# A change to a kernel

A Trainium2 kernel in raw Bass. Each change is traced through the code before it is run; then its result is given, and at the end why.

## The inputs

The reference program's inputs, by name, type and shape:

~~~text
x: float32 [8, 256, 256]
ctx_1024: float32 [8, 120, 256]
g_xattn: float32 [1]
g_ffn: float32 [1]
L0_xattn_w_q: float32 [256, 1024]
L0_xattn_w_kv: float32 [256, 2048]
L0_xattn_w_out: float32 [1024, 256]
L0_xattn_b_out: float32 [256]
L0_ffn_W1: float32 [8, 1024, 256]
L0_ffn_W2: float32 [8, 256, 1024]
L0_ffn_Wr: float32 [8, 256]
~~~

## The kernel

This version passes the check below. Parts that the changes do not touch are left out, as marked.

~~~python
from contextlib import ExitStack
import numpy as np
import concourse.bass as bass
from concourse import mybir
ALU = mybir.AluOpType
ACT = mybir.ActivationFunctionType
AX = mybir.AxisListType
F32 = mybir.dt.float32
F16 = mybir.dt.float16
BF16 = mybir.dt.bfloat16
I32 = mybir.dt.int32
U32 = mybir.dt.uint32
P = 128
B, N, D = 8, 256, 256
# ... lines 15 to 17 left out
E, DFF = 8, 1024
# ... lines 19 to 48 left out
PRODUCT_ORDER = (("Awq", 4), ("Q3", 2), ("X2T", -1), ("Q1", 2), ("LG", -1), ("FE", -2), ("Ka", 2), ("Vb", 1), ("OT0a", 0),
                 ("MT1", 1), ("OT1b", 0), ("Kb", 2), ("A3", 2), ("OT0b", 0), ("Q2", 2), ("RK", -1), ("PJ1", 0),
                 ("FL", -30), ("XT", 3), ("PJ0", 0), ("Actx", 3), ("MT0", 2), ("Awk", 3), ("AM", 2), ("OT1a", 1),
                 ("Va", 2), ("Q0", 3),)
FULL_ORDER = (("Awq", 4), ("Q3", 2), ("X2T", -1), ("Q1", 2), ("LG", -1), ("FE", -2), ("Ka", 2), ("Vb", 1), ("OT0a", 0),
              ("MT1", 1), ("OT1b", 0), ("Kb", 2), ("A3", 2), ("OT0b", 0), ("Q2", 2), ("RK", -1), ("FL", -30),
              ("PJ1", 0), ("XT", 3), ("PJ0", 0), ("Actx", 3), ("MT0", 2), ("Awk", 3), ("AM", 2), ("OT1a", 1), ("Va", 2),
              ("Q0", 3),)
HIGH_ORDER = (("Q3", 1), ("Q1", 1), ("Ka", 1), ("Vb", 0), ("OT0a", -1), ("OT1b", -1), ("OT0b", -1), ("Kb", 1),
              ("Q2", 1), ("XT", 2), ("OT1a", 0), ("Va", 1), ("Q0", 2),)
FREE_ORDER = (("OT0b", -1), ("RK", -2), ("Q2", 1), ("PJ1", -1), ("XT", 2), ("PJ0", -1), ("Awk", 2), ("MT0", 1),
              ("AM", 1), ("OT1a", 0), ("Awq", 3), ("Va", 1), ("Q0", 2), ("Q3", 2), ("X2T", -1), ("Actx", 3), ("Q1", 2),
# ... lines 61 to 78 left out
        self.before = {}
# ... lines 80 to 114 left out
def build(nc, x, ctxT, wq, wkv, wo, bo, gx, gf, w1, w2, wr, out, xn2_dram, table, w1_dram):
    ctx = ExitStack()
    with ctx:
# ... lines 118 to 437 left out
        def _(pool):
# ... lines 439 to 504 left out
            def p_low(b, u, h):
                if not 0 <= b < B:
                    return
                g = UNITS * b + u
                pool.wait_ge(exp_done[h], g + 1)
                pool.tensor_tensor(pT[g % 2][:, 1, h, :], pT32[:, h, :], pT[g % 2][:, 0, h, :],
                                   ALU.subtract).then_inc(pT_low[h], 1)
            def residual(b, t):
                if not 0 <= b < B:
                    return
                pool.wait_ge(xres_in[t], 16 * (b + 1))
                if b == 0:
                    pool.wait_ge(tanh_done, 2)
                pool.tensor_tensor(xres[t][:], xres[t][:], bout[:], ALU.add).then_inc(xb_done[t], 1)
            def scatter(b, t):
# ... lines 520 to 528 left out
            def norm2_factors(b):
# ... lines 530 to 544 left out
            def split_low(q, i, k):
# ... lines 546 to 571 left out
            def find_rows(b, late):
# ... lines 573 to 589 left out
                    for i in range(NT):
                        pool.wait_ge(xn2_out[i], 16 * ((B if t else EARLY_B) + 1))
                if t >= XG:
                    pool.wait_ge(xs_full, t - XG + 1)
                pool.indirect_dma_start(out=xg[t % XG][:], out_offset=None, in_=xn2_dram[0:rows],
                                        in_offset=bass.IndirectOffsetOnAxis(row_of[:, t:t + 1], 0)).then_inc(xg_in[t % XG], 16)
            def add(t):
                rows = EARLY_B * N if t < EARLY else T + P
                if t in (0, EARLY):
                    for i in range(NT):
                        pool.wait_ge(x2_out[i], 16 * ((B if t else EARLY_B) + i))
                most = 16 * ((t + 1) // 2)
                if t in (1, 2):
                    pool.wait_ge(y_added[1 - t % 2], most)
                elif t:
                    if t in (3, EARLY):
                        pool.wait_ge(turns_done, 1 + (t == EARLY))
                    turn = pool.value_load(add_wait[0:1, t:t + 1], min_val=most - 16, max_val=most)
                    pool.wait_ge(y_added[1 - t % 2], turn)
                    pool.tensor_tensor(turn_over[:, t:t + 1], row_id[:], row_id[:], ALU.mult)
                if t >= 2:
                    pool.wait_ge(y_added[t % 2], 16 * (t // 2))
                pool.wait_ge(y_done, t + 1)
                pool.indirect_dma_start(out=out[0:rows], out_offset=bass.IndirectOffsetOnAxis(row_of[:, t:t + 1], 0),
                                        in_=yt[t % XG][:], in_offset=None, compute_op=ALU.add).then_inc(y_added[t % 2], 16)
            def tile_gather(b, t):
                if b == B - 1:
                    gather(t)
# ... lines 618 to 673 stand in the diff
                add(t)
        @block.scalar
        def _(act):
            act.dma_start(tg[:, 0:1], gx.unsqueeze(0).to_broadcast((P, 1))).then_inc(small_in, 16)
            act.dma_start(tg[:, 1:2], gf.unsqueeze(0).to_broadcast((P, 1))).then_inc(small_in, 16)
            act.dma_start(bout[:], bo.unsqueeze(0).to_broadcast((P, D))).then_inc(small_in, 16)
            act.dma_start(wrs[:], wr).then_inc(small_in, 16)
            def tanh_gates(b):
                if b == 0:
                    act.wait_ge(small_in, 64)
                    nc.scalar.activation(tg[:], tg[:], ACT.Tanh).then_inc(tanh_done, 1)
            def load_silu(b):
                if b == B - 1:
                    nc.scalar.activation(amax[:, 0:1], logit_scale[:], ACT.Silu)
            def weight_high(b, i, j):
                if b:
                    return
                lo, hi = PIECES[i][j]
                act.wait_ge(up_done[min(i, 3)], 1 if i < 3 else i - 2)
                nc.scalar.activation(half(i, 0, lo, hi), RAWS[i][:, :, lo:hi], ACT.Copy,
                                     scale=up[:, i:i + 1]).then_inc(w_high[i][j], 1)
            def bank_full(name, b):
                act.wait_ge(job_full, JOBS.fulled(name, b))
                return j_bank[JOBS.bank(name, b)]
            def x_high(b):
                if not 0 < b < B:
                    return
                if b > 1:
# ... lines 702 to 705 left out
            def k_high(b, i):
                if not 0 <= b < B:
                    return
                if b >= 2:
                    act.wait_ge(st_full, UNITS * (b - 2) + 2 * i + 2)
                src = bank_full("K" + "ab"[i], b)
                nc.scalar.activation(kT[b % 2][:, 0, 4 * i:4 * i + 4, :], src[:, 0:4 * M].rearrange("p (c m) -> p c m", m=M),
                                     ACT.Copy, scale=DOWN_KV).then_inc(job_high, 1)
            def v_high(b, i):
                if not 0 <= b < B:
                    return
                if b >= 2:
                    act.wait_ge(av_full, 2 * (UNITS * (b - 2) + 2 * i + 2))
                src = bank_full("V" + "ab"[i], b)
                nc.scalar.activation(v[b % 2][:, 0, 8 * i:8 * i + 8, 0:DH], src[0:M, :].rearrange("p (h d) -> p h d", d=DH),
                                     ACT.Copy, scale=DOWN_KV).then_inc(job_high, 1)
            def q_high(b, q):
                if not 0 <= b < B:
                    return
                if b >= 2:
                    act.wait_ge(st_full, UNITS * (b - 2) + 2 * (q // 2) + 2)
                src = bank_full(f"Q{q}", b)
                nc.scalar.activation(qT[b % 2][:, 0, 2 * q:2 * q + 2, :], src[:].rearrange("p (c n) -> p c n", c=2),
                                     ACT.Copy, scale=DOWN_Q).then_inc(job_high, 1)
            def o_high(b, t, i):
                if not 0 <= b < B:
                    return
                if b:
                    act.wait_ge(job_full, JOBS.fulled(f"PJ{t}", b - 1))
                src = bank_full(f"OT{t}" + "ab"[i], b)
                nc.scalar.activation(oT[t][:, 0, 4 * i:4 * i + 4, :], src[:].rearrange("p (c n) -> p c n", c=4),
                                     ACT.Copy).then_inc(job_high, 1)
            def exps(b, u, h):
# ... lines 739 to 752 left out
            def gate_ratio(b):
# ... lines 754 to 772 left out
            def norm2(b):
# ... lines 774 to 782 left out
            def weight_sum(q, i):
                if not 0 <= q < E:
                    return
                act.wait_ge(stage_in[i], 16 * (q + 1))
                if q or i:
                    act.wait_ge(amc_done, 2 * q + i)
                nc.scalar.activation(w2_part(E - 1, 1, 0, 2048), stage[i][:], ACT.Abs,
                                     accum_out=amc[:, 2 * q + i:2 * q + i + 1]).then_inc(amc_done, 1)
# ... lines 791 to 802 left out
            def weight_diagonals(q):
# ... lines 804 to 813 left out
            def split_high(q, i, k):
# ... lines 815 to 846 left out
                nc.scalar.activation(xsT[par][:, 0].rearrange("p k n -> p (k n)"), s_bank[par][:, 0:D],
                                     ACT.Copy, scale=UP_X).then_inc(xs_high, 1)
            def later(sem, t, a):
                count = t * 2 + a + 1 if isinstance(t, int) else act.to_reg(t * 2 + a + 1)
                act.wait_ge(tables_done, 1 if isinstance(t, int) and t < EARLY else 2)
                act.wait_ge(sem, count)
            def hidden(t, a, par):
                early = isinstance(t, int) and t < 2
                free = None if early else t * 2 + a - 3 if isinstance(t, int) else act.to_reg(t * 2 + a - 3)
                later(z_full, t, a)
                if not early:
                    act.wait_ge(h_low, free)
                elif t == 0 and a == 0:
                    act.wait_ge(st_full, UNITS * (B - 1))
                    act.wait_ge(max_full, 4 * (B - 1))
                    act.wait_ge(av_full, 2 * UNITS * (B - 1))
                cols = slice(512 * a, 512 * a + 512)
                nc.scalar.activation(hf[par][:, cols], z_bank[a][:], ACT.Silu,
                                     scale=z_scale[:, bass.ds(t, 1)]).then_inc(silu_done, 1)
                used = None if early else t - 1 if isinstance(t, int) else act.to_reg(t - 1)
                later(silu_done, t, a)
                if not early:
                    act.wait_ge(y_full, used)
                nc.scalar.activation(hT[par][:, 0, 4 * a:4 * a + 4, :], hf[par][:, cols].rearrange("p (c n) -> p c n", c=4),
                                     ACT.Copy, scale=h_scale[:, bass.ds(t, 1)]).then_inc(h_high, 1)
            def tile_high(b, t):
                if b == B - 1:
                    xs_part(t, t % 2)
# ... lines 875 to 890 stand in the diff
                split_high(p, 1, 0)
                k_high(p + 1, 0)
                v_high(p, 1)
                weight_high(p, 3, 1)
                o_high(p - 1, 0, 0)
                exps(p, 1, 0)
# ... lines 897 to 956 stand in the diff
                for a in range(2):
                    hidden(t, a, par)
            run_tiles(act, step)
        @block.vector
        def _(dve):
            chain = Chain(dve, dve_chain)
            for i in range(2):
                for h in range(2):
                    nc.vector.memset(v[i][:, h, :, DH:DH + 1], 1.0 - h).then_inc(zero_done, 1)
            for i in range(2):
                nc.vector.memset(nmp[i][:], 0.0).then_inc(zero_done, 1)
            nc.vector.memset(exp_bias[:], LN_UP_P).then_inc(zero_done, 1)
            nc.vector.memset(x2[1][:], 0.0).then_inc(spare_zero, 1)
            def constants(b):
                if b:
                    return
                dve.wait_ge(ident_done, IDENT)
                nc.vector.tensor_copy(identb[:], ident[:]).then_inc(zero_done, 1)
                for i in range(2):
                    chain.link(nc.vector.memset(entry[i][:], 0.0))
                chain.link(nc.vector.tensor_copy(base[0][:], seg[:]))
            def x_stats(b, part):
                if b:
                    return
                if part == 0:
                    dve.wait_ge(xin_in, 16)
                    src, t0, n, done = xin, 0, NT, stats0_done
# ... lines 984 to 1085 left out
            def v_low(b, i):
                if not 0 <= b < B:
                    return
                src = bank_high("V" + "ab"[i], b)
                low(v[b % 2][:, 1, 8 * i:8 * i + 8, 0:DH], src[0:M, :].rearrange("p (h d) -> p h d", d=DH),
                    v[b % 2][:, 0, 8 * i:8 * i + 8, 0:DH], DOWN_KV, job_free)
            def q_low(b, q):
                if not 0 <= b < B:
                    return
                src = bank_high(f"Q{q}", b)
                low(qT[b % 2][:, 1, 2 * q:2 * q + 2, :], src[:].rearrange("p (c n) -> p c n", c=2),
                    qT[b % 2][:, 0, 2 * q:2 * q + 2, :], DOWN_Q, job_free)
            def o_low(b, t, i):
                if not 0 <= b < B:
                    return
                src = bank_high(f"OT{t}" + "ab"[i], b)
                low(oT[t][:, 1, 4 * i:4 * i + 4, :], src[:].rearrange("p (c n) -> p c n", c=4), oT[t][:, 0, 4 * i:4 * i + 4, :],
                    1.0, job_free)
            def max_rows(b, hf):
                if not 0 <= b < B:
                    return
                if b:
                    dve.wait_ge(st_full, UNITS * (b - 1) + 2 * hf + 2)
                src = bank_full(f"MT{hf}", b)
                nc.vector.tensor_copy(mT[:, hf, :], src[:, 0:N]).then_inc(job_free, 1)
            def add_residual(b, t):
# ... lines 1112 to 1125 left out
            def norm2_rows(b):
                if not 0 <= b < B:
                    return
                if b:
                    dve.wait_ge(job_full, JOBS.fulled("LG", b - 1))
                src = bank_full("X2T", b)
                nc.vector.tensor_copy(xn2T[:].rearrange("p t k n -> p (t k n)"), src[:]).then_inc(job_free, 1)
            def weight_scales(q):
                if not 0 <= q < E:
                    return
                power, up2, src = pw12[:, :, q], upw[q % 2][:], bank_full("AM", q)
                nc.vector.tensor_reduce(power, src[:, 0:2 * (P + 1)].rearrange("p (i n) -> p i n", i=2), AX.X, ALU.max).then_inc(job_free, 1)
                dve.wait_ge(job_free, JOBS.freed("AM", q))
                chain.link(nc.vector.tensor_scalar(power.bitcast(U32), power.bitcast(U32), EXPONENT, None, ALU.bitwise_and))
                nc.vector.tensor_scalar(up2.bitcast(I32), power.bitcast(I32), -1.0, UP_W_OVER, ALU.mult, ALU.add).then_inc(upw_done, 1)
            def slots(b):
                if not 0 <= b < B:
                    return
                src = bank_full("RK", b)
                chain.link(nc.vector.tensor_tensor(slot_e[:], src[:, 0:2 * E].rearrange("p (t e) -> p t e", t=NT),
                                                   base[b % 2][:].unsqueeze(1).to_broadcast([P, NT, E]), ALU.add))
                nc.vector.tensor_tensor(base[1 - b % 2][:], src[:, 2 * E:3 * E], base[b % 2][:], ALU.add).then_inc(job_free, 1)
            def choose(b):
# ... lines 1149 to 1169 left out
            def route(b):
# ... lines 1171 to 1177 left out
                with nc.allow_low_precision(reason="slots are whole numbers below 2^24"):
# ... lines 1179 to 1185 left out
            def split_low(q, i, k):
# ... lines 1187 to 1194 left out
            def row_max(b, c):
# ... lines 1196 to 1213 left out
            def norm_o(b, u, t):
# ... lines 1215 to 1228 left out
            def count_tiles(b, late, stage):
                if b != (EARLY_B, B)[late] - 1:
                    return
                (count_of_each, count_before, place_tiles)[stage](b, late)
# ... lines 1233 to 1262 left out
            def tile_experts(b, late):
# ... lines 1264 to 1271 left out
            def add_turns(b, late):
# ... lines 1273 to 1289 left out
            def tile_scales(b, late, stage):
                if b != B - 1:
                    return
                (expert_scales, up_scales, down_scales)[stage](late)
# ... lines 1294 to 1313 left out
            def row_ids(b, late):
                if b != (EARLY_B, B)[late] - 1:
                    return
                src, c = bank_full(FOUND[late], b), part(late)
                nc.vector.tensor_copy(row_of[:, c], src[:, 0:c.stop - c.start]).then_inc(rows_done, 1)
                nc.vector.tensor_copy(gate_y[:, c], src[:, 64:64 + c.stop - c.start]).then_inc(job_free, 1)
            def tile_gates(b, late):
                if b != B - 1:
                    return
                c = part(late)
                dve.wait_ge(job_free, JOBS.freed(FOUND[late], (EARLY_B, B)[late] - 1))
                nc.vector.tensor_tensor(gate_y[:, c], gate_y[:, c], y_scale[:, c], ALU.mult).then_inc(tables_done, 1)
            def xs_rest(t, par):
                dve.wait_ge(xs_high, t + 1)
                nc.vector.scalar_tensor_tensor(out=xsT[par][:, 1].rearrange("p k n -> p (k n)"), in0=s_bank[par][:, 0:D],
                                               scalar=UP_X, in1=xsT[par][:, 0].rearrange("p k n -> p (k n)"), op0=ALU.mult,
                                               op1=ALU.subtract).then_inc(xs_low, 1)
            def h_split(t, a, par):
                dve.wait_ge(h_high, t * 2 + a + 1)
                nc.vector.scalar_tensor_tensor(out=hT[par][:, 1, 4 * a:4 * a + 4, :],
                                               in0=hf[par][:, 512 * a:512 * a + 512].rearrange("p (c n) -> p c n", c=4),
                                               scalar=h_scale[:, bass.ds(t, 1)], in1=hT[par][:, 0, 4 * a:4 * a + 4, :],
                                               op0=ALU.mult, op1=ALU.subtract).then_inc(h_low, 1)
            def y_gated(t, buf):
                dve.wait_ge(y_full, t + 1)
                if t >= XG:
                    dve.wait_ge(y_added[t % 2], 16 * ((t - XG) // 2 + 1))
                nc.vector.tensor_scalar(yt[buf][:], y_place(t), gate_y[:, bass.ds(t, 1)], None,
                                        ALU.mult).then_inc(y_done, 1)
            def tile_low(b, t):
                if b == B - 1:
                    xs_rest(t, t % 2)
            def tile_h_low(b, t, a):
                if b == B - 1:
                    h_split(t, a, t % 2)
# ... lines 1349 to 1476 stand in the diff
                for a in range(2):
                    h_split(t, a, par)
                y_gated(t - 1, (TILES - 2) % XG if last else (buf - 2) % XG)
            run_tiles(dve, step)
            y_gated(TILES - 1, (TILES - 1) % XG)
        @block.tensor
        def _(pe):
            pe.wait_ge(ident_done, IDENT)
            def three(out, lhs, rhs):
                n = len(lhs)
                for i in range(n):
                    for a, c in ((0, 0), (0, 1), (1, 0)):
                        ins = pe.matmul(out, lhs[i](a), rhs[i](c), start=(i == 0 and a + c == 0),
                                        stop=(i == n - 1 and a == 1))
                return ins
            def plain(out, lhs, rhs):
                for i in range(len(lhs)):
                    ins = pe.matmul(out, lhs[i], rhs[i], start=(i == 0), stop=(i == len(lhs) - 1))
                return ins
            def bank_free(name, b):
                if (name, b) in JOBS.before:
                    pe.wait_ge(job_free, JOBS.freed(*JOBS.before[name, b]))
                return j_bank[JOBS.bank(name, b)]
            def filler(n):
                for _ in range(n):
                    pe.matmul(o_bank[:, 0:P], onesb[:], onesb[:], start=True, stop=True)
            def spare(name, b, n):
                if b != B - 1:
                    return
                dst = bank_free(name, b)
                for _ in range(n):
                    pe.matmul(dst[:, 0:P], onesb[:], onesb[:], start=True, stop=True)
# ... lines 1509 to 1538 left out
            def v_product(b, i):
# ... lines 1540 to 1573 left out
            def o_T(b, t, i):
# ... lines 1575 to 1582 left out
            def max_T(b, hf):
                if not 0 <= b < B:
                    return
                dst = bank_free(f"MT{hf}", b)
                pe.wait_ge(max_read, 4 * b + 2 * hf + 2)
                for t in range(NT):
                    ins = pe.matmul(dst[:, t * P:(t + 1) * P], nmp[hf][:, t, :], identb[:], start=True, stop=True)
                ins.then_inc(job_full, 1)
# ... lines 1591 to 1606 left out
            def out_product(b, t, i):
# ... lines 1608 to 1621 left out
            def norm2_T(b):
# ... lines 1623 to 1631 left out
            def logits(b):
# ... lines 1633 to 1642 left out
            def ranks(b):
# ... lines 1644 to 1653 left out
            def row_scores(b, n):
# ... lines 1655 to 1672 left out
            def col_scores(b, u):
# ... lines 1674 to 1694 left out
            def values(b, u, t):
# ... lines 1696 to 1711 left out
            def find_T(b, late):
# ... lines 1713 to 1739 left out
                        pe.wait_ge(exp_done[h], UNITS * B)
                for q in range(4):
                    c = (4 * a + q) * P
                    ins = three(z_bank[a][:, q * P:(q + 1) * P],
                                [lambda p, kc=kc: w1_tile[buf][:, p, kc, c:c + P] for kc in range(KC)],
                                [lambda p, kc=kc: xsT[par][:, p, kc, :] for kc in range(KC)])
                ins.then_inc(z_full, 1)
            def down_product(e, t, par):
                pe.wait_ge(h_low, t * 2 + 2)
                if t == LISTED + 1:
                    pe.wait_ge(job_free, JOBS.n_free)
                if t:
                    pe.wait_ge(y_done, t - 1 if t > LISTED else t)
                ins = three(y_place(t), [lambda a, fc=fc: hT[par][:, a, fc, :] for fc in range(FC)],
                            [lambda a, fc=fc: w2s[:, bass.ds(e, 1), a, fc, :].rearrange("p e d -> p (e d)") for fc in range(FC)])
                ins.then_inc(y_full, 1)
            def tile_T(b, t):
                if b == B - 1:
                    rows_T(t, t % 2, t % XG, t // XG)
            def tile_up(b, t, a):
                if b == B - 1:
                    up_half(t, a, t % 2, t % XG, t // XG)
            def tile_down(b, t):
                if b != B - 1:
                    return
                if t == 0:
                    pe.wait_ge(experts_done, 1)
                    pe.wait_ge(norm_done, 2 * UNITS * B)
# ... lines 1768 to 1861 stand in the diff
                e_before = expert(t - 1) if t == LISTED else last_expert[0]
                last_expert[0] = expert(t)
                if not last:
                    rows_T(t + 1, 1 - par, buf, before)
                for a in range(2):
                    up_half(t, a, par, t % XG, t // XG)
                down_product(e_before, t - 1, 1 - par)
            run_tiles(pe, step)
            down_product(last_expert[0], TILES - 1, (TILES - 1) % 2)
INPUTS = ("x", "ctxT", "wq", "wkv", "wo", "bo", "gx", "gf", "w1", "w2", "wr")
def kernel(x, ctx_1024, g_xattn, g_ffn, L0_xattn_w_q, L0_xattn_w_kv, L0_xattn_w_out, L0_xattn_b_out, L0_ffn_W1, L0_ffn_W2,
           L0_ffn_Wr):
    import concourse.bacc as bacc
    from concourse.bass_utils import run_bass_kernel_spmd
    def rows(a, k):
        return np.asarray(a).reshape(k, P, -1).transpose(1, 0, 2)
    layout = {
        "x": np.asarray(x).reshape(T, D),
        "ctxT": np.asarray(ctx_1024).reshape(B * M, KC, P).transpose(2, 1, 0),
        "wq": rows(L0_xattn_w_q, KC),
        "wkv": rows(L0_xattn_w_kv, KC),
        "wo": rows(L0_xattn_w_out, IC),
        "bo": np.asarray(L0_xattn_b_out),
        "gx": np.asarray(g_xattn),
        "gf": np.asarray(g_ffn),
        "w1": np.asarray(L0_ffn_W1).reshape(E, DFF, KC, P).transpose(0, 3, 2, 1),
        "w2": np.asarray(L0_ffn_W2).reshape(E, D, FC, P).transpose(0, 3, 2, 1),
        "wr": np.asarray(L0_ffn_Wr).reshape(E, KC, P).transpose(2, 1, 0),
# ... lines 1890 to 1900 left out
~~~

## The check

Each version is built for the chip and then run in the instruction-level simulator with its race detector on. The run must end, and the outputs must be finite and agree with the reference within bounds. A version can fail by a data race, a semaphore race, a deadlock, NaN or inf, wrong values, a read of memory that it has not written, or a refusal by the build. The simulator fills memory that was never written with NaN and refuses most reads of bytes that still belong to an earlier tile.

## Change 1, to the kernel above

~~~diff
--- before.py
+++ after.py
@@ -618,56 +618,83 @@
             def tile_add(b, t):
                 if b == B - 1:
                     add(t)
-            for p in range(-8, B + 3):
+            for p in range(-8, 0):
                 p_low(p + 6, 2, 1)
                 scatter(p + 4, 1)
                 norm2_factors(p + 5)
                 p_low(p + 6, 3, 0)
-                tile_add(p + 4, 2)
                 p_low(p + 6, 3, 1)
-                find_rows(p + 4, 0)
                 split_low(p + 7, 0, 1)
-                tile_gather(p + 6, 2)
                 split_low(p + 7, 0, 3)
                 norm_factors(p + 8, 0)
                 p_low(p + 7, 0, 0)
-                tile_add(p + 1, 4)
-                find_rows(p + 4, 1)
-                tile_gather(p + 6, 3)
-                tile_add(p + 4, 3)
-                tile_add(p + 1, 5)
                 p_low(p + 7, 0, 1)
-                tile_gather(p + 7, 0)
-                tile_gather(p + 7, 1)
-                tile_gather(p + 4, 9)
-                tile_add(p + 5, 0)
                 constants(p + 8)
                 split_low(p + 7 if p else E, 1, 2)
-                tile_add(p, 7)
                 split_low(p + 7 if p else E, 1, 3)
                 p_low(p + 7, 1, 0)
-                tile_gather(p + 6, 4)
                 p_low(p + 7, 1, 1)
-                tile_gather(p + 1, 12)
-                tile_add(p + 1, 6)
-                tile_gather(p + 1, 13)
-                tile_add(p - 3, 8)
                 norm_factors(p + 8, 1)
-                tile_gather(p + 5, 6)
-                tile_gather(p + 5, 7)
-                tile_gather(p + 4, 10)
                 weight_low(p + 8, 0, 0)
                 residual(p + 6, 1)
-                tile_gather(p + 6, 5)
-                tile_add(p + 5, 1)
                 residual(p + 6, 0)
                 norm_factors(p + 7, 2)
                 p_low(p + 7, 2, 0)
-                split_low(E - 1 if p == 0 else E, 1, 2)
-                split_low(E - 1 if p == 0 else E, 1, 3)
-                tile_gather(p + 5, 8)
                 scatter(p + 5, 0)
-                tile_gather(p + 2, 11)
+            p_low(6, 2, 1)
+            scatter(4, 1)
+            norm2_factors(5)
+            p_low(6, 3, 0)
+            p_low(6, 3, 1)
+            find_rows(4, 0)
+            split_low(7, 0, 1)
+            split_low(7, 0, 3)
+            p_low(7, 0, 0)
+            p_low(7, 0, 1)
+            tile_gather(7, 0)
+            tile_gather(7, 1)
+            p_low(7, 1, 0)
+            p_low(7, 1, 1)
+            residual(6, 1)
+            residual(6, 0)
+            p_low(7, 2, 0)
+            split_low(7, 1, 2)
+            split_low(7, 1, 3)
+            scatter(5, 0)
+            p_low(7, 2, 1)
+            scatter(5, 1)
+            norm2_factors(6)
+            p_low(7, 3, 0)
+            p_low(7, 3, 1)
+            tile_gather(7, 2)
+            tile_gather(7, 3)
+            tile_gather(7, 4)
+            residual(7, 1)
+            tile_gather(7, 5)
+            residual(7, 0)
+            scatter(6, 0)
+            scatter(6, 1)
+            norm2_factors(7)
+            tile_add(7, 0)
+            tile_gather(7, 6)
+            tile_gather(7, 7)
+            tile_add(7, 1)
+            tile_gather(7, 8)
+            scatter(7, 0)
+            scatter(7, 1)
+            tile_add(7, 2)
+            find_rows(7, 1)
+            tile_add(7, 3)
+            tile_gather(7, 9)
+            tile_gather(7, 10)
+            tile_gather(7, 11)
+            tile_add(7, 4)
+            tile_add(7, 5)
+            tile_gather(7, 12)
+            tile_add(7, 6)
+            tile_gather(7, 13)
+            tile_add(7, 7)
+            tile_add(7, 8)
             for t in range(LISTED - 1, TILES):
                 if t + XG + 1 < TILES:
                     gather(t + XG + 1)
@@ -875,16 +902,12 @@
             def tile_hidden(b, t, a):
                 if b == B - 1:
                     hidden(t, a, t % 2)
-            for p in range(-2, B + 21):
-                tile_hidden(p - 1, 0, 0)
+            for p in range(-2, 6):
                 norm2(p - 2)
-                tile_hidden(p - 14, 8, 0)
                 split_high(p, 1, 1)
                 weight_high(p + 1, 1, 0)
-                tile_hidden(p - 2, 2, 1)
                 q_high(p + 1, 3)
                 weight_max(p + 1, 3)
-                tile_hidden(p - 1, 0, 1)
                 exps(p, 0, 0)
                 q_high(p + 1, 1)
                 exps(p, 0, 1)
@@ -897,60 +920,114 @@
                 o_high(p - 1, 1, 1)
                 norm_x(p + 2)
                 exps(p, 1, 1)
-                tile_hidden(p - 21, 9, 1)
                 weight_high(p + 1, 1, 1)
-                tile_high(p - 8, 6)
                 weight_high(p + 1, 2, 0)
                 o_high(p - 1, 0, 1)
-                tile_high(p - 2, 4)
-                tile_hidden(p - 8, 4, 1)
                 k_high(p + 1, 1)
                 gate_ratio(p - 2)
-                tile_high(p - 21, 10)
                 weight_high(p, 4, 0)
                 weight_high(p, 4, 1)
-                tile_high(p - 1, 2)
-                tile_hidden(p - 13, 7, 1)
                 tanh_gates(p - 1)
                 q_high(p + 1, 2)
                 exps(p, 2, 0)
                 exps(p, 2, 1)
                 weight_sum(p + 1, 0)
                 x_high(p + 2)
-                tile_hidden(p - 8, 5, 0)
-                tile_hidden(p - 3, 3, 0)
                 weight_sum(p + 1, 1)
                 weight_diagonals(p + 1)
                 exps(p, 3, 0)
-                tile_hidden(p - 1, 1, 0)
                 weight_high(p + 1, 3, 0)
-                tile_hidden(p - 1, 1, 1)
                 weight_max(p + 2, 1)
-                tile_high(p, 0)
-                tile_hidden(p - 10, 6, 1)
                 exps(p, 3, 1)
-                tile_high(p - 13, 9)
-                tile_hidden(p - 10, 7, 0)
                 weight_high(p + 2, 0, 0)
                 weight_high(p + 2, 2, 1)
                 split_high(p + 1, 0, 0)
-                tile_high(p, 1)
-                tile_high(p - 1, 3)
-                tile_hidden(p - 19, 8, 1)
-                load_silu(p)
                 o_high(p, 1, 0)
                 v_high(p + 1, 0)
-                tile_hidden(p - 20, 9, 0)
-                tile_hidden(p - 1, 2, 0)
                 split_high(p + 1, 0, 1)
-                tile_hidden(p - 6, 3, 1)
-                tile_high(p - 5, 5)
                 q_high(p + 2, 0)
-                tile_hidden(p - 8, 5, 1)
-                tile_high(p - 9, 8)
-                tile_high(p - 8, 7)
-                tile_hidden(p - 8, 6, 0)
-                tile_hidden(p - 7, 4, 0)
+            norm2(4)
+            split_high(6, 1, 1)
+            q_high(7, 3)
+            exps(6, 0, 0)
+            q_high(7, 1)
+            exps(6, 0, 1)
+            split_high(6, 1, 0)
+            k_high(7, 0)
+            v_high(6, 1)
+            o_high(5, 0, 0)
+            exps(6, 1, 0)
+            o_high(5, 1, 1)
+            exps(6, 1, 1)
+            o_high(5, 0, 1)
+            k_high(7, 1)
+            gate_ratio(4)
+            q_high(7, 2)
+            exps(6, 2, 0)
+            exps(6, 2, 1)
+            weight_diagonals(7)
+            exps(6, 3, 0)
+            exps(6, 3, 1)
+            split_high(7, 0, 0)
+            o_high(6, 1, 0)
+            v_high(7, 0)
+            split_high(7, 0, 1)
+            norm2(5)
+            split_high(7, 1, 1)
+            exps(7, 0, 0)
+            exps(7, 0, 1)
+            split_high(7, 1, 0)
+            v_high(7, 1)
+            o_high(6, 0, 0)
+            exps(7, 1, 0)
+            o_high(6, 1, 1)
+            exps(7, 1, 1)
+            o_high(6, 0, 1)
+            gate_ratio(5)
+            exps(7, 2, 0)
+            exps(7, 2, 1)
+            exps(7, 3, 0)
+            tile_high(7, 0)
+            exps(7, 3, 1)
+            tile_high(7, 1)
+            load_silu(7)
+            o_high(7, 1, 0)
+            tile_hidden(7, 0, 0)
+            norm2(6)
+            tile_hidden(7, 0, 1)
+            o_high(7, 0, 0)
+            o_high(7, 1, 1)
+            o_high(7, 0, 1)
+            gate_ratio(6)
+            tile_high(7, 2)
+            tile_hidden(7, 1, 0)
+            tile_hidden(7, 1, 1)
+            tile_high(7, 3)
+            tile_hidden(7, 2, 0)
+            norm2(7)
+            tile_hidden(7, 2, 1)
+            tile_high(7, 4)
+            gate_ratio(7)
+            tile_hidden(7, 3, 0)
+            tile_high(7, 5)
+            tile_hidden(7, 3, 1)
+            tile_hidden(7, 4, 0)
+            tile_high(7, 6)
+            tile_hidden(7, 4, 1)
+            tile_hidden(7, 5, 0)
+            tile_hidden(7, 5, 1)
+            tile_high(7, 7)
+            tile_hidden(7, 6, 0)
+            tile_high(7, 8)
+            tile_hidden(7, 6, 1)
+            tile_hidden(7, 7, 0)
+            tile_hidden(7, 7, 1)
+            tile_high(7, 9)
+            tile_hidden(7, 8, 0)
+            tile_hidden(7, 8, 1)
+            tile_hidden(7, 9, 0)
+            tile_hidden(7, 9, 1)
+            tile_high(7, 10)
             def step(t, par, buf, before, last):
                 if not last:
                     xs_part(t + 1, 1 - par)
@@ -1349,128 +1426,184 @@
             def tile_gated(b, t):
                 if b == B - 1:
                     y_gated(t, t % XG)
-            for p in range(-3, B + 25):
+            for p in range(-3, 6):
                 x_stats(p + 3, 0)
-                tile_scales(p, 0, 0)
                 first_context(p + 1, 1)
-                tile_h_low(p - 6, 3, 0)
                 o_low(p - 1, 0, 1)
-                tile_low(p - 7, 6)
                 slots(p - 2)
                 out_scale(p - 1)
-                tile_scales(p, 0, 1)
-                tile_low(p - 3, 5)
                 route(p - 2)
-                tile_h_low(p - 24, 9, 0)
                 q_low(p + 1, 2)
-                tile_experts(p - 8, 1)
                 norm_o(p, 1, 0)
-                tile_h_low(p - 1, 0, 1)
                 weight_max(p + 3, 2)
                 row_max(p + 1, 1)
-                tile_scales(p, 0, 2)
                 add_residual(p - 1, 1)
-                tile_scales(p - 21, 1, 0)
-                tile_h_low(p - 22, 8, 0)
                 x_low(p + 2)
-                tile_low(p - 21, 8)
-                tile_gates(p, 0)
                 add_residual(p - 1, 0)
-                tile_low(p - 1, 2)
-                count_tiles(p - 7, 1, 2)
-                tile_h_low(p - 1, 1, 0)
-                tile_h_low(p - 1, 1, 1)
-                tile_h_low(p - 6, 3, 1)
                 weight_low(p + 1, 2, 0)
-                tile_h_low(p - 7, 5, 0)
-                count_tiles(p - 2, 0, 0)
                 attn_scales(p + 2, 1)
-                tile_h_low(p - 9, 6, 0)
                 norm_o(p, 1, 1)
                 weight_low(p, 3, 0)
-                count_tiles(p - 2, 0, 1)
-                count_tiles(p - 2, 0, 2)
                 first_context(p + 2, 0)
                 max_rows(p + 1, 0)
                 weight_low(p, 4, 0)
                 x_stats(p + 2, 1)
                 weight_max(p + 3, 0)
                 weight_scales(p + 1)
-                tile_scales(p - 21, 1, 1)
                 weight_low(p + 1, 1, 0)
                 weight_low(p + 1, 2, 1)
-                count_tiles(p - 6, 1, 0)
-                count_tiles(p - 6, 1, 1)
-                tile_low(p, 0)
                 score_scale(p + 2)
                 norm_o(p, 2, 0)
                 row_max(p + 1, 2)
-                tile_low(p, 1)
                 norm_o(p, 2, 1)
                 weight_low(p, 4, 1)
-                tile_gated(p - 3, 2)
                 split_low(p + 1, 0, 0)
                 o_low(p, 1, 0)
-                tile_gated(p - 24, 8)
-                tile_gated(p - 1, 0)
                 attn_scales(p + 3, 2)
                 v_low(p + 1, 0)
-                tile_h_low(p, 0, 0)
                 norm_o(p, 3, 0)
                 q_low(p + 2, 0)
-                tile_low(p - 1, 3)
-                tile_h_low(p - 1, 2, 0)
                 split_low(p + 1, 0, 2)
-                tile_gated(p - 23, 7)
                 q_low(p + 2, 3)
                 weight_max(p + 2, 4)
-                tile_low(p - 21, 9)
                 x_stats(p + 1, 2)
                 norm2_rows(p - 1)
-                tile_low(p - 9, 7)
-                tile_h_low(p - 21, 7, 0)
                 weight_low(p, 3, 1)
-                tile_gated(p - 21, 6)
                 attn_scales(p + 3, 0)
                 norm_o(p, 3, 1)
-                tile_gated(p - 1, 1)
                 q_low(p + 2, 1)
-                tile_h_low(p - 11, 6, 1)
-                tile_h_low(p - 6, 4, 0)
                 choose(p - 1)
                 row_max(p + 1, 3)
-                row_ids(p - 2, 0)
-                tile_experts(p - 2, 0)
                 k_low(p + 2, 0)
-                tile_h_low(p - 6, 4, 1)
                 v_low(p + 1, 1)
                 o_low(p, 0, 0)
-                tile_h_low(p - 22, 8, 1)
-                row_ids(p - 22, 1)
                 constants(p + 3)
                 norm_o(p + 1, 0, 0)
                 split_low(p + 1, 1, 1)
-                tile_h_low(p - 1, 2, 1)
-                tile_h_low(p - 21, 7, 1)
-                tile_h_low(p - 24, 9, 1)
-                tile_h_low(p - 7, 5, 1)
-                tile_gates(p - 23, 1)
-                add_turns(p - 24, 1)
-                tile_low(p - 25, 10)
                 o_low(p, 1, 1)
                 attn_scales(p + 2, 3)
                 max_rows(p + 1, 1)
                 split_low(p + 1, 1, 0)
                 row_max(p + 2, 0)
                 norm_o(p + 1, 0, 1)
-                tile_gated(p - 7, 4)
-                tile_low(p - 1, 4)
-                add_turns(p - 1, 0)
                 weight_low(p + 2, 1, 1)
                 k_low(p + 2, 1)
-                tile_gated(p - 6, 3)
-                tile_scales(p - 22, 1, 2)
-                tile_gated(p - 10, 5)
+            o_low(5, 0, 1)
+            slots(4)
+            route(4)
+            q_low(7, 2)
+            norm_o(6, 1, 0)
+            row_max(7, 1)
+            add_residual(5, 1)
+            add_residual(5, 0)
+            count_tiles(4, 0, 0)
+            norm_o(6, 1, 1)
+            count_tiles(4, 0, 1)
+            count_tiles(4, 0, 2)
+            max_rows(7, 0)
+            weight_scales(7)
+            norm_o(6, 2, 0)
+            row_max(7, 2)
+            norm_o(6, 2, 1)
+            split_low(7, 0, 0)
+            o_low(6, 1, 0)
+            v_low(7, 0)
+            norm_o(6, 3, 0)
+            split_low(7, 0, 2)
+            norm2_rows(5)
+            norm_o(6, 3, 1)
+            choose(5)
+            row_max(7, 3)
+            row_ids(4, 0)
+            tile_experts(4, 0)
+            v_low(7, 1)
+            o_low(6, 0, 0)
+            norm_o(7, 0, 0)
+            split_low(7, 1, 1)
+            o_low(6, 1, 1)
+            max_rows(7, 1)
+            split_low(7, 1, 0)
+            norm_o(7, 0, 1)
+            tile_scales(7, 0, 0)
+            o_low(6, 0, 1)
+            slots(5)
+            tile_scales(7, 0, 1)
+            route(5)
+            norm_o(7, 1, 0)
+            tile_scales(7, 0, 2)
+            add_residual(6, 1)
+            tile_gates(7, 0)
+            add_residual(6, 0)
+            norm_o(7, 1, 1)
+            tile_low(7, 0)
+            norm_o(7, 2, 0)
+            tile_low(7, 1)
+            norm_o(7, 2, 1)
+            o_low(7, 1, 0)
+            tile_h_low(7, 0, 0)
+            norm_o(7, 3, 0)
+            norm2_rows(6)
+            norm_o(7, 3, 1)
+            choose(6)
+            o_low(7, 0, 0)
+            o_low(7, 1, 1)
+            o_low(7, 0, 1)
+            slots(6)
+            route(6)
+            tile_h_low(7, 0, 1)
+            add_residual(7, 1)
+            add_residual(7, 0)
+            tile_low(7, 2)
+            tile_h_low(7, 1, 0)
+            tile_h_low(7, 1, 1)
+            tile_gated(7, 0)
+            tile_low(7, 3)
+            tile_h_low(7, 2, 0)
+            norm2_rows(7)
+            tile_gated(7, 1)
+            choose(7)
+            tile_h_low(7, 2, 1)
+            tile_low(7, 4)
+            add_turns(7, 0)
+            slots(7)
+            route(7)
+            tile_low(7, 5)
+            tile_gated(7, 2)
+            tile_h_low(7, 3, 0)
+            tile_h_low(7, 3, 1)
+            count_tiles(7, 1, 0)
+            count_tiles(7, 1, 1)
+            tile_h_low(7, 4, 0)
+            tile_h_low(7, 4, 1)
+            tile_gated(7, 3)
+            tile_low(7, 6)
+            count_tiles(7, 1, 2)
+            tile_h_low(7, 5, 0)
+            tile_h_low(7, 5, 1)
+            tile_gated(7, 4)
+            tile_experts(7, 1)
+            tile_h_low(7, 6, 0)
+            tile_low(7, 7)
+            tile_gated(7, 5)
+            tile_h_low(7, 6, 1)
+            tile_scales(7, 1, 0)
+            tile_low(7, 8)
+            tile_scales(7, 1, 1)
+            tile_low(7, 9)
+            tile_h_low(7, 7, 0)
+            tile_gated(7, 6)
+            tile_h_low(7, 7, 1)
+            tile_h_low(7, 8, 0)
+            tile_h_low(7, 8, 1)
+            row_ids(7, 1)
+            tile_scales(7, 1, 2)
+            tile_gated(7, 7)
+            tile_gates(7, 1)
+            tile_h_low(7, 9, 0)
+            tile_gated(7, 8)
+            tile_h_low(7, 9, 1)
+            add_turns(7, 1)
+            tile_low(7, 10)
             def step(t, par, buf, before, last):
                 if not last:
                     xs_rest(t + 1, 1 - par)
@@ -1768,94 +1901,134 @@
                     for k in range(4):
                         pe.wait_ge(w2_low[k], E)
                 down_product(expert(t), t, t % 2)
-            for p in range(-4, B + 35):
+            for p in range(-4, 6):
                 attn_maxima(p + 4, 2)
-                tile_down(p - 1, 1)
                 values(p, 3, 0)
-                tile_T(p - 1, 5)
                 q_product(p + 2, 3)
                 norm2_T(p - 1)
                 q_product(p + 2, 1)
-                tile_up(p - 1, 2, 1)
                 values(p, 3, 1)
                 row_scores(p + 1, 3)
                 logits(p - 1)
-                find_T(p - 2, 0)
                 k_product(p + 2, 0)
                 v_product(p + 1, 1)
                 o_T(p, 0, 0)
-                tile_T(p - 13, 8)
-                tile_up(p - 15, 7, 1)
                 col_scores(p + 1, 1)
                 max_T(p + 1, 1)
-                tile_up(p - 8, 4, 0)
                 values(p + 1, 0, 0)
-                tile_up(p - 1, 3, 0)
                 o_T(p, 1, 1)
-                tile_up(p - 1, 3, 1)
-                tile_up(p - 14, 7, 0)
                 k_product(p + 2, 1)
-                tile_up(p - 9, 5, 0)
                 attn_maxima(p + 2, 3)
-                tile_up(p, 1, 1)
                 row_scores(p + 2, 0)
-                tile_T(p - 15, 9)
                 values(p + 1, 0, 1)
                 o_T(p, 0, 1)
                 q_product(p + 2, 2)
-                tile_T(p - 8, 6)
                 col_scores(p + 1, 2)
-                tile_T(p - 8, 7)
                 row_scores(p + 2, 1)
-                tile_down(p - 7, 2)
                 ranks(p - 1)
                 out_product(p, 1, 0)
                 values(p + 1, 1, 0)
-                tile_up(p - 13, 6, 0)
                 out_product(p, 1, 1)
                 x_T(p + 3)
-                tile_down(p - 35, 8)
-                tile_up(p - 13, 6, 1)
                 out_product(p, 0, 0)
-                tile_T(p - 35, 10)
-                tile_T(p, 2)
                 out_product(p, 0, 1)
-                tile_T(p, 3)
-                tile_down(p, 0)
-                tile_up(p - 8, 4, 1)
                 attn_maxima(p + 3, 0)
-                spare("OT1a", p + 1, 18)
                 values(p + 1, 1, 1)
-                tile_up(p - 30, 9, 0)
-                find_T(p - 30, 1)
-                tile_down(p - 29, 6)
                 col_scores(p + 1, 3)
-                tile_up(p - 29, 8, 1)
                 row_scores(p + 2, 2)
-                tile_T(p + 1, 0)
                 max_T(p + 2, 0)
-                tile_T(p + 1, 1)
-                tile_up(p, 2, 0)
-                tile_up(p - 27, 8, 0)
-                tile_down(p - 8, 3)
-                tile_down(p - 13, 5)
                 attn_maxima(p + 3, 1)
-                tile_T(p, 4)
-                spare("OT1a", p + 1, 44)
                 values(p + 1, 2, 0)
                 weight_maxima(p + 2)
-                tile_up(p + 1, 0, 0)
                 o_T(p + 1, 1, 0)
-                tile_down(p - 34, 7)
                 v_product(p + 2, 0)
-                tile_up(p + 1, 0, 1)
-                tile_down(p - 12, 4)
-                tile_up(p - 34, 9, 1)
-                tile_up(p - 9, 5, 1)
                 values(p + 1, 2, 1)
-                tile_up(p + 1, 1, 0)
                 q_product(p + 3, 0)
                 col_scores(p + 2, 0)
+            values(6, 3, 0)
+            norm2_T(5)
+            values(6, 3, 1)
+            row_scores(7, 3)
+            logits(5)
+            find_T(4, 0)
+            v_product(7, 1)
+            o_T(6, 0, 0)
+            col_scores(7, 1)
+            max_T(7, 1)
+            values(7, 0, 0)
+            o_T(6, 1, 1)
+            values(7, 0, 1)
+            o_T(6, 0, 1)
+            col_scores(7, 2)
+            ranks(5)
+            out_product(6, 1, 0)
+            values(7, 1, 0)
+            out_product(6, 1, 1)
+            out_product(6, 0, 0)
+            out_product(6, 0, 1)
+            spare('OT1a', 7, 18)
+            values(7, 1, 1)
+            col_scores(7, 3)
+            tile_T(7, 0)
+            tile_T(7, 1)
+            spare('OT1a', 7, 44)
+            values(7, 2, 0)
+            tile_up(7, 0, 0)
+            o_T(7, 1, 0)
+            tile_up(7, 0, 1)
+            values(7, 2, 1)
+            tile_up(7, 1, 0)
+            values(7, 3, 0)
+            norm2_T(6)
+            values(7, 3, 1)
+            logits(6)
+            o_T(7, 0, 0)
+            o_T(7, 1, 1)
+            tile_up(7, 1, 1)
+            o_T(7, 0, 1)
+            ranks(6)
+            out_product(7, 1, 0)
+            out_product(7, 1, 1)
+            out_product(7, 0, 0)
+            tile_T(7, 2)
+            out_product(7, 0, 1)
+            tile_T(7, 3)
+            tile_down(7, 0)
+            tile_up(7, 2, 0)
+            tile_T(7, 4)
+            tile_down(7, 1)
+            tile_T(7, 5)
+            norm2_T(7)
+            tile_up(7, 2, 1)
+            logits(7)
+            tile_up(7, 3, 0)
+            tile_up(7, 3, 1)
+            ranks(7)
+            tile_down(7, 2)
+            tile_up(7, 4, 0)
+            tile_T(7, 6)
+            tile_T(7, 7)
+            tile_up(7, 4, 1)
+            tile_down(7, 3)
+            tile_up(7, 5, 0)
+            tile_up(7, 5, 1)
+            tile_down(7, 4)
+            tile_T(7, 8)
+            tile_up(7, 6, 0)
+            tile_up(7, 6, 1)
+            tile_down(7, 5)
+            tile_up(7, 7, 0)
+            tile_up(7, 7, 1)
+            tile_T(7, 9)
+            tile_up(7, 8, 0)
+            tile_down(7, 6)
+            tile_up(7, 8, 1)
+            tile_up(7, 9, 0)
+            find_T(7, 1)
+            tile_down(7, 7)
+            tile_up(7, 9, 1)
+            tile_down(7, 8)
+            tile_T(7, 10)
             pe.wait_ge(experts_done, 2)
             last_expert = [None]
             def step(t, par, buf, before, last):
~~~

### Trace

1. The hunks, in order.
 - Pool: `for p in range(-8, B + 3)` becomes `range(-8, 0)` without tile calls, followed by straight calls. It touches `pT`, `xres`, `xg`, `yt`, `row_of`, `y_added` and `xg_in`.
 - Activation: `range(-2, B + 21)` becomes `range(-2, 6)` plus straight calls. It touches `kT`, `v`, `qT`, `oT`, `hf`, `hT`, `stage`, `amc`, `job_high`, `amc_done` and `silu_done`.
 - Vector: `range(-3, B + 25)` becomes `range(-3, 6)` plus straight calls. It touches `job_free`, `upw_done`, `tables_done`, `y_done` and `h_low`.
 - Tensor: `range(-4, B + 35)` becomes `range(-4, 6)` plus straight calls. It touches the job banks, `z_bank`, `job_full`, `z_full` and `y_full`.
 No shape, buffer or PSUM bank is new. The question for each hunk is whether the straight list holds every call that did work in the removed trips, in a safe order.

2. Pool, kept loop, p = -8..-1. The removed `tile_add` and `tile_gather` calls run only when `b == B - 1`, which is 7. The largest argument is `tile_gather(p + 7, 0)` at p = -1, giving 6, so none did work. The removed `split_low(E - 1 if p == 0 else E, ...)` passes E there. Other `split_low` bodies use `0 <= q < E`-style bounds, but Pool's own body is left out. Trip 0 later gives `split_low(7, 1, 2)` and `(7, 1, 3)` after `p_low(7, 2, 0)`, as before.

3. Pool, straight part.
 - p = 0 by the old body: `p_low(6,2,1)`, `scatter(4,1)`, `norm2_factors(5)`, `p_low(6,3,0)`, `p_low(6,3,1)`, `find_rows(4,0)`, two splits, `p_low(7,0,*)`, gathers 0 and 1, `p_low(7,1,*)`, `residual(6,1)`, `residual(6,0)`, `p_low(7,2,0)`, splits, `scatter(5,0)`. The new list agrees.
 - p = 1 gives gathers 2, 3, 4, `residual(7,1)`, gather 5, `residual(7,0)`, `scatter(6,0)`; it agrees.
 - p = 3 gives `scatter(7,1)`, add 2, `find_rows(7,1)`, add 3, gathers 9 and 10. p = 5 gives gather 11. p = 6 gives adds 4 and 5, gather 12, add 6, gather 13. p = 7 gives add 7 and p = 10 gives add 8. All agree.
 - `norm_factors(7, 2)` of p = 0 is absent. Its body is left out, so it cannot be judged here. The Vector partner `x_stats` returns on `if b:`, which fits an omission.

4. Does the early part depend on EARLY_B? The list uses `find_rows(4, 0)`, `count_tiles(4, 0, ...)` and `row_ids(4, 0)`, which fits EARLY_B = 5. The constant is left out. All engines agree on 4, so nothing contradicts it.

5. Activation, trip p = 6 by the old body: `norm2(4)`, `split_high(6,1,1)`, `q_high(7,3)`, `exps(6,0,0)`, `q_high(7,1)`, `exps(6,0,1)`, `split_high(6,1,0)`, `k_high(7,0)`, `v_high(6,1)`, `o_high(5,0,0)`, `exps(6,1,0)`, `o_high(5,1,1)`, `exps(6,1,1)`, `o_high(5,0,1)`, `k_high(7,1)`, `gate_ratio(4)`, `q_high(7,2)`, `exps(6,2,0)`, `exps(6,2,1)`. The new list agrees so far. Next the old body has `weight_sum(p + 1, 0)`, `x_high(p + 2)`, `weight_sum(p + 1, 1)`, `weight_diagonals(p + 1)`. The new list goes from `exps(6, 2, 1)` straight to `weight_diagonals(7)`.

6. Was `weight_sum(7, i)` empty? Its guard is `if not 0 <= q < E: return` and E = 8, so q = 7 does work. `x_high(8)` is empty by `0 < b < B`, but the two sums are not. The kept loop ends at p = 5, whose last sums are `weight_sum(6, 0)` and `weight_sum(6, 1)`. No other printed call gives q = 7. So two activations are lost.

7. What the lost calls carried: `act.wait_ge(stage_in[i], 16 * (q + 1))`, that is 128; then `act.wait_ge(amc_done, 2 * q + i)`, 14 and 15; then `accum_out=amc[:, 2 * q + i:...]` into columns 14 and 15; then `.then_inc(amc_done, 1)`.
 Counts: the first trip (p = -1, q = 0) raises `amc_done` to 2; a middle trip (q = 3) takes it from 6 to 8; q = 6 takes it from 12 to 14. In the old kernel q = 7 makes it 16. Now it stays at 14, and columns 14 and 15 have no printed writer.

8. Who needs them? `weight_diagonals(7)` is still called, and the Tensor loop at p = 5 still calls `weight_maxima(7)`; Vector still calls `weight_scales(7)`, which reads bank `AM` for q = 7. The body of `weight_diagonals` is left out, so its wait is not visible. The visible chain inside `weight_sum` waits for `amc_done` even between two activations of the same engine, and a reader of columns 2q and 2q+1 would need a count of 2q + 2, 16 for q = 7. The Trainium skill's Vector engine page reports that a same-engine read after write without a semaphore reads stale data, including a ScalarE accumulator output used as the next operand; a race detector would ask for that wait too. With 14 reached and 16 asked, Activation would stop there.

9. How the stop would spread: Activation never reaches `exps(6, 3, 0)`. Tensor, in order, would stall at `weight_maxima(7)` of p = 5 for the diagonals. Vector would stall at `weight_scales(7)` in `bank_full("AM", 7)`. Pool would stall at `p_low(6, 3, 0)`, whose `pool.wait_ge(exp_done[h], g + 1)` needs the exponential never issued. If the unseen body had no such wait, columns 14 and 15 would be read unwritten.

10. Remaining Activation trips. p = 7 gives `norm2(5)` through `o_high(7,1,0)` with `tile_high(7,0)`, `tile_high(7,1)` and `load_silu(7)` in the old places; p = 8 starts `tile_hidden(7,0,0)`, `norm2(6)`, `tile_hidden(7,0,1)`. Both agree.

11. Vector. p = 6 keeps `weight_scales(7)`, `max_rows(7, *)` and `row_max(7, *)` in order; p = 7 interleaves `tile_scales(7,0,*)` with `slots(5)`, `route(5)` and `norm_o(7,1,0)` as before. Removed calls for p ≤ 5 have arguments at most 5, and the early calls of `count_tiles`, `row_ids` and `tile_experts` at most 3, so they were empty.

12. Tensor. p = 6 opens `values(6,3,0)`, `norm2_T(5)` and so on, as the old body gives; `weight_maxima(8)` should be empty, and `weight_maxima(7)` falls in the kept trip p = 5. Spares for b = 7 appear with 18 and 44. The order agrees.

13. Weighing: the loss of `weight_sum(7, 0)` and `weight_sum(7, 1)` is certain on every schedule. Its first visible effect is most likely an unmet count of 16 on `amc_done` against 14, so all engines stop. An unwritten read is second, should the unseen consumer not wait. The forecast is a deadlock.

Verdict before the run: it deadlocks (chance of passing: 4 in 100).

### Result

The version deadlocked.

~~~text
DeadlockException: Deadlock detected!
simulate(): machine quiescent with 14 timeline(s) still parked — deadlock:
  Core 0: ACT is stuck at I-3123 (Activation, kernel.py:839): amc_done (Sem180) is 14 and must be >= 16. Everything found on this core that adds to it has run; ACT I-3018 (Activation, kernel.py:816) is the last in program order.
  Core 0: DVE is stuck at I-5149 (TensorReduce, kernel.py:1214): job_full (Sem151) is 147 and must be >= 148. PE I-9842 (Matmult, kernel.py:1729) would add 1, but PE is stuck at it; 26 more instructions would add to it.
  Cor
~~~

## Trying a fix

Steps 6 to 8 found it: `weight_sum(7, 0)` and `weight_sum(7, 1)` are missing. The message confirms ACT with `amc_done` 14, needing 16; DVE's `job_full` 147 against 148 waits behind PE. The text is cut after that. The straight list must regain both calls before `weight_diagonals(7)`.

~~~diff
--- before.py
+++ after.py
@@ -966,4 +966,6 @@
             exps(6, 2, 0)
             exps(6, 2, 1)
+            weight_sum(7, 0)
+            weight_sum(7, 1)
             weight_diagonals(7)
             exps(6, 3, 0)
~~~

The two calls raise `amc_done` from 14 to 16 and fill columns 14 and 15, in the order of the old trip, before `split_high(7, 0, 0)`. No other printed call that did work appears lost on the four engines. The main risk is a left-out guard: `norm_factors(7, 2)` of Pool is gone, and it likely works for batch 0 only, like `x_stats`. A pass is expected. Chance of passing: 93 in 100.

The patched version passed the check.

The run confirms that the two calls are enough for the simulator's check; the patched version was not run on a chip. The patch cures the fault: it issues the lost work itself, adds no wait beyond those of the old trip, and gives up no part of the change. The forecast's remark on `norm_factors(7, 2)` guesses at a left-out body. The pass only shows that its absence does not trip the check. The check asks for no other mending.

## Why change 1 failed

The rule that decides the case comes from the code and the message: a wait for a count needs every increment that makes up that count to be issued. Before the change, the argument `p + 1` carried both sums to q = 7 without a separate line for that trip. A chip would hang as well, since the Trainium skill's page "Debugging Trainium Hangs" lists unsatisfiable semaphore waits as a cause; not run.

The trace in hindsight. Step 6 decided it, and the counts of step 7 hold. Step 2 is unsupported where it says what bounds other `split_low` bodies use, since no `split_low` body is printed; the deciding steps do not rest on it. In step 4, "All engines agree on 4" is too wide: Pool, Vector and Tensor carry such calls, and Activation's printed list has none. Step 8 rested on the left-out body of `weight_diagonals`; the message bears out a wait for 16 on Activation. Step 9's conditional branch, an unwritten read of columns 14 and 15, did not arise; its stall at Vector agrees with the message, and the Pool stall is in no printed line of it. The doubts over the dropped `norm_factors(7, 2)` (step 3), EARLY_B (step 4) and `weight_maxima(8)` (step 12) rested on left-out lines; the patched version keeps those edits and passes, so the check does not object to them. The agreement in steps 5 and 11 also passes over dropped calls of trip p = 6 whose bodies are left out, among them `weight_max(7, 3)` and `norm_x(8)` on Activation and `out_scale(5)` on Vector; that they did no work is not shown by the printed code, and the pass shows only that the check does not miss them.

To carry over. When a guarded loop is unrolled into a straight list of calls, test each dropped call's argument against its own guard: here q < E admits 7, and two lost calls took two increments that a kept reader waits for.
